# A change to a kernel

A Trainium2 kernel in raw Bass. Each change is traced through the code before it is run; then its result is given, and at the end why.

## The inputs

From the reference program:

~~~python
kernel_name = 'mk_conv_preact_d2_conv_nchw16_35c695'
~~~

The reference program's inputs, by name, type and shape:

~~~text
x: float32 [8, 16, 512, 512]
L0_conv_w_fft_real: float32 [16, 16, 3, 3, 3]
L0_conv_w_fft_imag: float32 [16, 16, 3, 3, 3]
L0_conv_rot_w: float32 [3, 16]
L0_conv_rot_b: float32 [3]
L0_conv_bn_gamma: float32 [3]
L0_conv_bn_beta: float32 [3]
L1_conv_weight: float32 [16, 16, 3, 3]
~~~

## The kernel

This version passes the check below. Parts that the changes do not touch are left out, as marked.

~~~python
import math
from contextlib import ExitStack
import concourse.bass as bass
from concourse import mybir
F32 = mybir.dt.float32
F16 = mybir.dt.float16
BF16 = mybir.dt.bfloat16
I32 = mybir.dt.int32
ALU = mybir.AluOpType
ACT = mybir.ActivationFunctionType
AX = mybir.AxisListType
B, C, H, W = 8, 16, 512, 512
P = 128
NPIX = H * W
GROUP = 2
K3 = 27
PITCH = W // 2 + 1
TROWS = H // 4 + 1
FOUT = TROWS * PITCH
FIN = (TROWS + 1) * PITCH + 1
BANK = 512
CB = 2
CH = CB * BANK
NFULL = FOUT // CH
NCH = NFULL + 1
TAIL = FOUT - NFULL * CH
EDGE = TAIL + PITCH + 2
ROWS_CH = 4
ALL = B * NCH
PASSES = [(whl, xhl, dj) for whl, xhl in ((0, 0), (1, 0), (0, 1)) for dj in range(2)]
NX = 4
NO = 3
AHEAD = 4
LAG = NCH + 2
RING = NCH + 4
RCOLS = RING * CH
NXT = PITCH + 3
SLOTS = 4
TRAIL = 2
GN_EPS, BN_EPS = 1e-5, 1e-5
YS = 16.0
WS = 64.0
X1S = YS * WS
HS = 4.0
VALID = NPIX // 8
TAIL0 = NFULL - 3
PARTS = [(0, 10), (10, 20), (20, TAIL0)]
def by_act(b, n):
    return n < TAIL0 and (n % 3 != 0 if b == 0 else 0 < n < 3)
def dve_chunks(b, lo, hi):
    return [n for n in range(lo, hi) if not by_act(b, n)]
def act_chunks(b):
    return [n for n in range(TAIL0) if by_act(b, n)]
PART_AT = CB * 6 * max(len(dve_chunks(b, 0, TAIL0)) for b in range(2))
TAIL_AT = PART_AT + 3 * (len(PARTS) + 1)
STATS = TAIL_AT + CB * 6 * (NFULL - TAIL0) + 6
NACT = max(len(act_chunks(b)) for b in range(2))
PXP = NPIX // P
ACHUNK = 2048
NACH = PXP * C // ACHUNK
ASLOTS = 8
AROUND = 4
ABLK = ACHUNK // P
AS = 2.0 ** -8
_COLS = [("gm", 128), ("id0", 256), ("id1", 256), ("pmask", 2), ("row0", 1), ("rown", 1)]
_FIRST = [("mask_g", 128), ("fold", 16), ("rep", 128), ("pair", 16), ("id16", 16),
          ("ones", 128), ("u", 9), ("v", 9), ("trig", 4), ("quarter", 1), ("image", 8)]
def places(table):
    at, found = 0, {}
    for name, width in table:
        found[name] = (at, at + width)
        at += width
    return found, at
COL, NCONST = places(_COLS)
FCOL, NFIRST = places(_FIRST)
JOBS = []
JOB0, JOB1 = {}, {}
for _g in range(ALL + LAG):
    if _g < ALL:
        JOB0[_g] = len(JOBS)
        JOBS.append((0, _g))
    if _g >= LAG:
        JOB1[_g - LAG] = len(JOBS)
        JOBS.append((1, _g - LAG))
def l1_chunk(h):
    k = h % NCH
    return NFULL if k == 0 else k - 1
def conv_program(nc, x_pix, x_tiles, wf, rotw, small, w1band, consts, firsts, out):
    ctx = ExitStack()
    with ctx:
        def sb(name, shape, dt=F32):
            return ctx.enter_context(nc.sbuf_tensor(name, shape, dt))
        def sem(name):
            return ctx.enter_context(nc.semaphore(name))
        big = sb("x1", [P, RCOLS])
        x1 = big[:, :].bitcast(F16).rearrange("p (f n) -> p f n", f=2)
        nat = sb("nat", [P, 2, NX * CH + NXT], F16)
        xin = sb("xin", [P, NX, CH])
        outb = sb("outb", [P, NO, CH])
        wc0 = sb("wc0", [P, 2, 2, 2, 2, 64], F16)
        wc1 = sb("wc1", [P, 2, 2, 2, 2, 64], F16)
        cst = sb("cst", [P, NCONST])
        w32 = sb("w32", [P, 256])
# ... lines 104 to 109 left out
        act_sum = sb("act_sum", [P, 2, NACT])
        sm = sb("sm", [P, 40])
        bias = sb("bias", [P, 4])
        chl = sb("chl", [P, 2], F16)
        smallp = sb("smallp", [P, 9])
        rw = sb("rw", [C, 3])
        ps = ctx.enter_context(nc.psum_tensor("ps", [P, 8, BANK], F32))
        psf = ps[:, :, :].rearrange("p a b -> p (a b)")
        taps = nc.dram_tensor("taps_scratch", [B, C, 5, 5, C], F32).ap()
        at_ = [0]
        def early(width, parts=P):
            a = at_[0]
            at_[0] = a + width
            return big[0:parts, a:a + width]
        apix = early(ASLOTS * ACHUNK).rearrange("p (s n) -> p s n", s=ASLOTS)
# ... lines 125 to 127 left out
        zpad = early(400)
        tapsb = early(256, 9 * B)
        TAPS_AT = at_[0]
        early(at_[0] % 2)
        alo = early(AROUND * ACHUNK // 2).bitcast(BF16).rearrange("p (s k c) -> p s k c", s=AROUND, k=ABLK)
        ahi = early(AROUND * ABLK * (P + 2) // 2).bitcast(F16).rearrange("p (s k c) -> p s k c", s=AROUND, k=ABLK)
        first = early(NFIRST)
        zerof = early(P + 1)
        wfs = early(256, 2 * K3)
        zt, zu = early(9 * B, 2 * K3), early(9 * B, 2 * K3)
        zc = early(384)
        assert at_[0] <= RCOLS
        TAPS_SLOT = min((TAPS_AT - 256) // (CH // 2), RING - 1)
        def c(name, parts=P):
            if name in COL:
                a, z = COL[name]
                return cst[0:parts, a:z]
            a, z = FCOL[name]
            return first[0:parts, a:z]
        const_in = sem("const_in")
        a_in = [sem(f"a_in{s}") for s in range(ASLOTS)]
        a_gram = sem("a_gram")
        a_hi = sem("a_hi")
        a_lo = sem("a_lo")
        a_zero = sem("a_zero")
        a_part = sem("a_part")
        a_mask = sem("a_mask")
        zpe = sem("zpe")
        zve = sem("zve")
        zac = sem("zac")
        zdma = sem("zdma")
        taps_rest = sem("taps_rest")
        x_in = [sem(f"x_in{s}") for s in range(NX)]
        w_in = sem("w_in")
        w_soft = sem("w_soft")
        pad_done = sem("pad_done")
        hi0_ready = sem("hi0_ready")
        lo0_ready = sem("lo0_ready")
        w0_ready = sem("w0_ready")
        lower_done = sem("lower_done")
        pe_done = sem("pe_done")
        summed = sem("summed")
        hi1_ready = sem("hi1_ready")
        lo1_done = sem("lo1_done")
        wrapped = sem("wrapped")
        st_in = sem("st_in")
        st_pe = sem("st_pe")
        st_read = sem("st_read")
        l1_ready = sem("l1_ready")
        seeded = sem("seeded")
        alpha_ready = sem("alpha_ready")
        bias_ready = sem("bias_ready")
        o_done = sem("o_done")
        out_done = [sem(f"out_done{s}") for s in range(NO)]
        dve_step = sem("dve_step")
        pool_step = sem("pool_step")
        passed = sem("passed")
        def hold(eng, signal, value):
            eng.wait_ge(signal, value)
            eng.sem_inc(passed, 1)
        block = ctx.enter_context(nc.Block())
        stat = {name: sm[:, k:k + 1] for k, name in enumerate(
            ("A1", "V1", "fA", "E1", "kp", "d", "u", "spare", "A", "Q", "M", "neg", "v", "half", "seed", "y", "h", "cc",
             "alpha", "S", "SS"))}
        def taps_out(eng, b, signal):
            for row in range(3):
                eng.dma_start(taps[b, :, 1 + row, 1:4, :].rearrange("c q o -> q c o"),
                              tapsb[9 * b + 3 * row:9 * b + 3 * row + 3, :].rearrange("q (c o) -> q c o", c=C)
                              ).then_inc(signal, 16)
        def load_weights(eng, b, groups, signal):
            for half, r in groups:
                for ci in range(2):
                    g = ((half * 2 + r) * 2 + ci) * C
                    for rows, m in (((r, 4), 0),) if half == 0 else (((2 + r, 2), 0), ((r, 2), 128)):
                        eng.dma_start(w32[g:g + C, m:m + 64 * rows[1]].rearrange("c (a m) -> c a m", m=64),
                                      taps[b, :, rows[0]:rows[0] + rows[1], ci:ci + 4, :].rearrange(
                                          "c a q o -> c a (q o)")).then_inc(signal, 16)
        def reads(n):
            return CH if n < NFULL else TAIL + 1
        def writes(n):
            return CH if n < NFULL else TAIL
        def banks_of(n):
            return (reads(n) + BANK - 1) // BANK
        def psum_of(job, width):
            at_ = (job % SLOTS) * CH
            return psf[:, at_:at_ + width]
        def x1_slot(g):
            return (g % RING) * CH
        @block.sync
        def _(sp):
            for dst, src in ((cst[:, :], consts), (first, firsts), (rw[:, :], rotw), (smallp[:, :], small),
                             (wfs, wf), (w132[:, :], w1band)):
                sp.dma_start(dst, src).then_inc(const_in, 16)
            with sp.Fori(0, B) as b:
                with sp.Fori(0, NACH // ASLOTS) as jj:
                    for s in range(ASLOTS):
                        k = b * NACH + jj * ASLOTS + s
                        hold(sp, a_lo, k + 1)
                        sp.dma_start(apix[:, s, :], x_pix[b, :, bass.ds((jj * ASLOTS + s) * ACHUNK, ACHUNK)]
                                     ).then_inc(a_in[s], 16)
            def load_x(g):
                b, n = divmod(g, NCH)
                if g >= NX:
                    sp.wait_ge(lo0_ready, g - NX + 1)
                sp.dma_start(xin[:, g % NX, 0:writes(n)], x_tiles[b, :, n * CH:n * CH + writes(n)]
                             ).then_inc(x_in[g % NX], 16)
            for g in range(NX):
                load_x(g)
            hold(sp, zve, Z_ZPAD)
            sp.dma_start(taps.rearrange("b c p q o -> (b c) (p q o)"), zpad).then_inc(zdma, 16)
            hold(sp, zdma, 16)
            hold(sp, zve, Z_TAPS)
            taps_out(sp, 0, zdma)
            hold(sp, zdma, 16 * 4)
            load_weights(sp, 0, ((1, 0), (1, 1)), w_in)
            def store(h):
                b, n = h // NCH, l1_chunk(h)
                sp.wait_ge(o_done, h + 1)
                sp.dma_start(out[b, :, n * CH:n * CH + writes(n)], outb[:, h % NO, 0:writes(n)]
                             ).then_inc(out_done[h % NO], 16)
            for g in range(NX, 2 * NX):
                load_x(g)
            for g in range(ALL + LAG):
                b, n = divmod(g, NCH)
                if g + 2 * NX < ALL:
                    load_x(g + 2 * NX)
                if n == 8 and b < B - 1:
                    sp.wait_ge(w0_ready, b + 1)
                    sp.wait_ge(taps_rest, 16 * 3 * (B - 1))
                    load_weights(sp, b + 1, ((0, 0), (0, 1), (1, 0), (1, 1)), w_in)
                if g >= LAG:
                    store(g - LAG)
            for s in range(NO):
                sp.wait_ge(out_done[s], 16 * ((ALL - s + NO - 1) // NO))
        @block.tensor
        def _(pe):
            pe.sem_inc(a_gram, AROUND)
            pe.wait_ge(a_zero, 1)
            with pe.Fori(0, B // 2) as bb:
                for h in range(2):
                    b = bb * 2 + h
                    accs = [ps[:, 2 * part + h, 0:P + 1] for part in range(2)]
                    pe.wait_ge(a_mask, b + 1)
                    for acc in accs:
                        nc.tensor.matmul(acc, zerof[:, 0:P], zerof[:, 0:P + 1], start=True, stop=False)
                    with pe.Fori(0, NACH // ASLOTS) as jj:
                        for s in range(ASLOTS):
                            pe.wait_ge(a_lo, b * NACH + jj * ASLOTS + s + 1 + ASLOTS)
                            for q in range(ABLK):
                                rhs = ahi[:, s % AROUND, q, 0:P + 1]
                                nc.tensor.matmul(accs[0], ahi[:, s % AROUND, q, 0:P], rhs, start=False, stop=False)
                                mm = nc.tensor.matmul(accs[1], alo[:, s % AROUND, q, :], rhs, start=False, stop=False)
                            mm.then_inc(a_gram, 1)
                    for acc in accs:
                        mm = nc.tensor.matmul(acc, zerof[:, 0:P], zerof[:, 0:P + 1], start=False, stop=True)
                    mm.then_inc(zpe, 1)
            def mm(out_, lhs, rhs, last=True):
                m = nc.tensor.matmul(out_, lhs, rhs, start=True, stop=True)
                if last:
                    m.then_inc(zpe, 1)
            pe.wait_ge(const_in, 16 * 6)
            pe.wait_ge(zve, Z_SUMS)
            for h in range(2):
                mm(ps[0:C, 2 + h, 0:512], c("fold"), gmask[:, 4 * h:4 * h + 4, :].rearrange("p b q -> p (b q)"), False)
            mm(ps[0:C, 4, 0:B], c("fold"), colsum)
            pe.wait_ge(zve, Z_MOM)
            mm(ps[0:C, 4, 16:32], c("pair", C), zc[0:C, 0:16])
            pe.wait_ge(zve, Z_WA)
            for b in range(B):
                mm(ps[0:C, 4, 64 + 3 * b:67 + 3 * b], gram[:, b, :], zc[0:C, 72 + 3 * b:75 + 3 * b], b == B - 1)
            pe.wait_ge(zve, Z_FORMS)
            mm(ps[:, 5, 0:72], c("ones", C), zc[0:C, 96:168], False)
            mm(ps[:, 5, 128:160], c("rep", C), zc[0:C, 320:352])
            pe.wait_ge(zve, Z_T)
            mm(ps[0:9 * B, 6, 0:256], zt, wfs)
            pe.wait_ge(zve, Z_MOST)
            mm(ps[0:C, 7, 0:B], zc[0:9 * B, 352:368], c("image", 9 * B))
            pe.wait_ge(zve, Z_BOUND)
            mm(ps[:, 7, 16:24], c("ones", C), zc[0:C, 368:376])
            def quarter(layer, i, n, job, k, half, kind, q, first, last):
                whl, xhl, dj = PASSES[k]
                rows = slice(64 * half, 64 * half + 64)
                w = min(BANK, reads(n) - q * BANK)
                off = q * BANK + dj + (PITCH if half != kind and kind else 0)
                bank = CB * (job % SLOTS) + q
                lhs = (wc0 if layer == 0 else wc1)[rows, (i // NCH) % 2, whl, kind, dj, :]
                if layer == 0:
                    a = (i % NX) * CH + off
                    return nc.tensor.matmul(ps[64 * kind:64 * kind + 64, bank, 0:w], lhs, nat[rows, xhl, a:a + w],
                                            start=first, stop=last)
                a = x1_slot((i // NCH) * NCH + n) + off
                done = 0
                while done < w:
                    z = (a + done) % RCOLS
                    part = min(w - done, RCOLS - z)
                    ins = nc.tensor.matmul(ps[64 * kind:64 * kind + 64, bank, done:done + part], lhs,
                                           x1[rows, xhl, z:z + part], start=first and done == 0, stop=last and done + part == w)
                    done += part
                return ins
            def chunk_of(job):
                layer, i = JOBS[job]
                return i % NCH if layer == 0 else l1_chunk(i)
            def ready(job):
                layer, i = JOBS[job]
                b, k = divmod(i, NCH)
                if layer == 0:
                    pe.wait_ge(lo0_ready, i + 1 if k == NFULL else i + 2)
                    if k == 0:
                        pe.wait_ge(w0_ready, b + 1)
                elif k == 0:
                    pe.wait_ge(wrapped, b + 1)
                    pe.wait_ge(l1_ready, b + 1)
                if job >= SLOTS:
                    layer, i = JOBS[job - SLOTS]
                    if layer == 0:
                        pe.wait_ge(lo1_done, i + 1)
                        if i % NCH == NFULL:
                            pe.wait_ge(st_read, i // NCH + 1)
                    else:
                        pe.wait_ge(o_done, i + 1)
            pe.wait_ge(zve, Z_S)
            banks = [(job, q) for job in range(len(JOBS)) for q in range(banks_of(chunk_of(job)))]
            means = {JOB0[b * NCH + NFULL] + 3: b for b in range(B)}
            for at_ in range(len(banks) + TRAIL):
                if at_ < len(banks):
                    job, q = banks[at_]
                    if q == 0:
                        ready(job)
                    if q == banks_of(chunk_of(job)) - 1 and job in means:
                        b = means[job]
                        pe.wait_ge(st_in, b + 1)
                        nc.tensor.matmul(ps[:, CB * ((job - 3) % SLOTS) + 1, 0:2], c("gm"), sm[:, 8:10],
                                         start=True, stop=True).then_inc(st_pe, 1)
                if at_ >= TRAIL:
                    pe.wait_ge(lower_done, at_ - TRAIL + 1)
                for k in range(len(PASSES)):
                    if at_ < len(banks):
                        layer, i = JOBS[job]
                        for kind in range(2):
                            done = quarter(layer, i, chunk_of(job), job, k, 0, kind, q, k == 0, False)
                        if k == len(PASSES) - 1:
                            done.then_inc(lower_done, 1)
                    if at_ >= TRAIL:
                        job1, q1 = banks[at_ - TRAIL]
                        layer1, i1 = JOBS[job1]
                        for kind in range(2):
                            done = quarter(layer1, i1, chunk_of(job1), job1, k, 1, kind, q1, False,
                                           k == len(PASSES) - 1)
                        if k == len(PASSES) - 1 and q1 == banks_of(chunk_of(job1)) - 1:
                            done.then_inc(pe_done, 1)
        @block.scalar
        def _(act):
            with act.Fori(0, B) as b:
                with act.Fori(0, NACH // ASLOTS) as jj:
                    for s in range(ASLOTS):
                        act.wait_ge(a_in[s], 16 * (b * (NACH // ASLOTS) + jj + 1))
                        act.wait_ge(a_gram, b * NACH + jj * ASLOTS + s + 1)
                        nc.scalar.activation(ahi[:, s % AROUND, :, 0:P], apix[:, s, :].rearrange("p (k c) -> p k c", c=P),
                                             ACT.Identity, scale=AS).then_inc(a_hi, 1)
            act.wait_ge(zve, Z_VAR)
            nc.scalar.activation(zc[0:C, 48:64], zc[0:C, 32:48], ACT.Sqrt).then_inc(zac, 1)
            act.wait_ge(zve, Z_BNVAR)
            nc.scalar.activation(zc[:, 176:179], zc[:, 172:175], ACT.Sqrt).then_inc(zac, 1)
            act.wait_ge(zve, Z_ANGLE)
            nc.scalar.activation(zc[:, 232:240], zc[:, 224:232], ACT.Tanh, bias=zc[:, 188:189]).then_inc(zac, 1)
            act.wait_ge(zac, 3)
            nc.scalar.activation(zc[:, 248:256], zc[:, 232:240], ACT.Sin, bias=c("quarter"), scale=math.pi / 4
                                 ).then_inc(zac, 1)
            act.wait_ge(zac, 4)
            trig = c("trig", 2 * K3)
            for k in range(2):
                nc.scalar.activation(zc[0:2 * K3, 256 + 8 * k:264 + 8 * k], zc[0:2 * K3, 248:256], ACT.Sin,
                                     bias=trig[:, 2 * k + 1:2 * k + 2], scale=trig[:, 2 * k:2 * k + 1]).then_inc(zac, 1)
            def hi0(g):
                b, n = divmod(g, NCH)
                w = CH if n < NFULL else EDGE
                act.wait_ge(pad_done, g + 1)
                if g >= NX:
                    act.wait_ge(pe_done, JOB0[g - NX] + 1)
                nc.scalar.activation(nat[:, 0, (g % NX) * CH:(g % NX) * CH + w], xin[:, g % NX, 0:w], ACT.Identity,
                                     scale=gnp[:, 1, b:b + 1]).then_inc(hi0_ready, 1)
            def hi1(g):
                b, n = divmod(g, NCH)
                at_ = x1_slot(g)
                if g == TAPS_SLOT:
                    act.wait_ge(taps_rest, 16 * 3 * (B - 1))
                act.wait_ge(summed, g + 1)
                if by_act(b, n):
                    k = act_chunks(b).index(n)
                    nc.scalar.activation(x1[:, 0, at_:at_ + CH], psum_of(JOB0[g], CH), ACT.Identity,
                                         scale=gnp[:, 5, b:b + 1], accum_out=act_sum[:, 0, k:k + 1])
                    nc.scalar.activation(x1[:, 1, at_:at_ + CH].bitcast(BF16), psum_of(JOB0[g], CH), ACT.Square,
                                         scale=gnp[:, 5, b:b + 1], accum_out=act_sum[:, 1, k:k + 1]
                                         ).then_inc(hi1_ready, 1)
                    return
                nc.scalar.activation(x1[:, 0, at_:at_ + writes(n)], psum_of(JOB0[g], writes(n)), ACT.Identity,
                                     scale=gnp[:, 5, b:b + 1]).then_inc(hi1_ready, 1)
            def finish(h):
                b, n = h // NCH, l1_chunk(h)
                if h % NCH == 0:
                    act.wait_ge(bias_ready, b + 1)
                if h >= NO:
                    act.wait_ge(out_done[h % NO], 16 * (h // NO))
                act.wait_ge(pe_done, JOB1[h] + 1)
                nc.scalar.activation(outb[:, h % NO, 0:writes(n)], psum_of(JOB1[h], writes(n)), ACT.Identity,
                                     bias=bias[:, b % 2:b % 2 + 1], scale=1.0 / (HS * X1S)).then_inc(o_done, 1)
            for g in range(NX):
                hi0(g)
            for g in range(ALL + LAG):
                early = g < ALL and g >= NCH and by_act(*divmod(g, NCH))
                if early:
                    hi1(g)
                if g + NX < ALL:
                    hi0(g + NX)
                if g < ALL and not early:
                    hi1(g)
                if g >= LAG:
                    finish(g - LAG)
        @block.gpsimd
        def _(pool):
            G = nc.gpsimd
            steps = [0]
            def link(ins):
                ins.then_inc(pool_step, 1)
                steps[0] += 1
                pool.wait_ge(pool_step, steps[0])
            def meet(views):
                for a, z in views:
                    last = G.tensor_tensor(z, a, z, ALU.add)
                link(last)
                for a, z in views:
                    last = G.tensor_copy(a, z)
                link(last)
            def column_ends(b, lo, hi):
                base = b * NCH * CH
                t = lo
                while t < hi:
                    lap = [(base + t * PITCH + s) // RCOLS for s in (0, PITCH - 1)]
                    z = t + 1
                    while z < hi and [(base + z * PITCH + s) // RCOLS for s in (0, PITCH - 1)] == lap:
                        z += 1
                    a, e = [(base + t * PITCH + s) % RCOLS for s in (0, PITCH - 1)]
                    span = (z - t - 1) * PITCH + 1
                    meet([(x1[:, part, a:a + span:PITCH], x1[:, part, e:e + span:PITCH]) for part in range(2)])
                    t = z
            def row_ends(b):
                base = b * NCH * CH
                done = 0
                while done < PITCH:
                    a, z = ((base + t * PITCH + done) % RCOLS for t in (0, TROWS - 1))
                    w = min(PITCH - done, RCOLS - a, RCOLS - z)
                    meet([(x1[:, part, a:a + w], x1[:, part, z:z + w]) for part in range(2)])
                    done += w
# ... lines 481 to 485 left out
            for b in range(B):
# ... lines 487 to 503 left out
                for part in range(2):
                    last = G.tensor_copy(x1[:, part, at_ + TAIL:at_ + EDGE],
                                         chl[:, part:part + 1].to_broadcast([P, EDGE - TAIL]))
                last.then_inc(wrapped, 1)
        @block.vector
        def _(ve):
            V = nc.vector
# ... lines 511 to 532 left out
            steps = [0]
            def post(ins):
                ins.then_inc(dve_step, 1)
                steps[0] += 1
                return steps[0]
            def after(step):
                ve.wait_ge(dve_step, step)
            def pad(g):
                b, n = divmod(g, NCH)
                mean = gnp[:, 0, b:b + 1]
                slot = xin[:, g % NX, :]
                ve.wait_ge(x_in[g % NX], 16 * (g // NX + 1))
                if n == 0:
                    V.tensor_copy(slot[:, 0:PITCH], mean.to_broadcast([P, PITCH]))
                    lo, rows = PITCH, ROWS_CH - 1
                elif n == NFULL:
                    V.tensor_copy(slot[:, TAIL:EDGE], mean.to_broadcast([P, EDGE - TAIL]))
                    lo, rows = TAIL - PITCH, 1
                else:
                    lo, rows = ROWS_CH * n, ROWS_CH
                V.tensor_copy(slot[:, lo:lo + (rows - 1) * PITCH + 1:PITCH], mean.to_broadcast([P, rows])
                              ).then_inc(pad_done, 1)
            def lo0(g):
                b, n = divmod(g, NCH)
                w = CH if n < NFULL else EDGE
                a = (g % NX) * CH
                ve.wait_ge(hi0_ready, g + 1)
                ins = V.scalar_tensor_tensor(nat[:, 1, a:a + w], xin[:, g % NX, 0:w], gnp[:, 1, b:b + 1],
                                             nat[:, 0, a:a + w], ALU.mult, ALU.subtract)
                if g % NX == 0:
                    after(post(ins))
                    ins = V.tensor_copy(nat[:, :, NX * CH:NX * CH + NXT], nat[:, :, 0:NXT])
                ins.then_inc(lo0_ready, 1)
            count = [0]
            def go(ins):
                count[0] += 1
                ins.then_inc(zve, 1)
                return count[0]
            def need(step):
                ve.wait_ge(zve, step)
            def link(ins):
                need(go(ins))
                return count[0]
            pe_steps = [B]
            act_steps = [0]
            def after_pe():
                pe_steps[0] += 1
                ve.wait_ge(zpe, pe_steps[0])
            def after_act(times=1):
                act_steps[0] += times
                ve.wait_ge(zac, act_steps[0])
            def at(k, n):
                assert k == n, (k, n)
# ... lines 586 to 607 left out
            def newton(inv, std, var, tmp):
                link(V.reciprocal(inv, std))
                link(V.tensor_tensor(tmp, inv, inv, ALU.mult))
                link(V.scalar_tensor_tensor(tmp, tmp, -0.5, var, ALU.mult, ALU.mult))
                link(V.scalar_tensor_tensor(inv, tmp, 1.5, inv, ALU.add, ALU.mult))
# ... lines 613 to 615 left out
            def by_form(a):
                return a.unsqueeze(2).to_broadcast([C, B, 3])
# ... lines 618 to 636 left out
            def bo(a):
                return a.rearrange("p (b o) -> p b o", o=3)
            def ob(a):
                return a.rearrange("p (b o) -> p o b", o=3)
            def by_b(a):
                return a.unsqueeze(1).to_broadcast([P, B, 3])
# ... lines 643 to 666 left out
            def by_image(a):
                return a.unsqueeze(2).to_broadcast([n2, B, 9])
            def by_tap(a):
                return a.unsqueeze(1).to_broadcast([n2, B, 9])
# ... lines 671 to 686 left out
            at(link(V.tensor_scalar(gnp[:, 5, :], gnp[:, 5, :], HS, None, ALU.mult)), Z_S)
            def lo1(g):
                b, n = divmod(g, NCH)
                at_ = x1_slot(g)
                ve.wait_ge(hi1_ready, g + 1)
                V.scalar_tensor_tensor(x1[:, 1, at_:at_ + writes(n)], psum_of(JOB0[g], writes(n)), gnp[:, 5, b:b + 1],
                                       x1[:, 0, at_:at_ + writes(n)], ALU.mult, ALU.subtract).then_inc(lo1_done, 1)
            def by_columns(job, lo, rows):
                pairs = bass.AP(tensor=psf.tensor, offset=(job % SLOTS) * CH + lo, ap=[psf.ap[0], [PITCH, rows], [1, 2]])
                return post(V.tensor_tensor(pairs, pairs, c("pmask").unsqueeze(1).to_broadcast([P, rows, 2]), ALU.mult))
            def one_column(job, at_, side):
                one = psum_of(job, CH)[:, at_:at_ + 1]
                return post(V.tensor_tensor(one, one, c("pmask")[:, side:side + 1], ALU.mult))
# ... lines 700 to 713 left out
            def sums(g):
                b, n = divmod(g, NCH)
                if by_act(b, n):
                    ve.sem_inc(summed, 1)
                    return
                acc = psum_of(JOB0[g], CH)
                for k in range((writes(n) + BANK - 1) // BANK):
                    at_ = (TAIL_AT + (n - TAIL0) * CB * 6 if n >= TAIL0 else len(dve_chunks(b, 0, n)) * CB * 6) + 6 * k
                    ins = V.bn_stats(stats[:, at_:at_ + 6], acc[:, k * BANK:min((k + 1) * BANK, writes(n))])
                ins.then_inc(summed, 1)
            def high(dst, src, kind):
                return V.tensor_copy(dst[:, 0, kind].rearrange("p d (a m) -> p a d m", a=2),
                                     src[:, 128 * kind:128 * kind + 128].rearrange("p (a d m) -> p a d m", a=2, d=2))
            def low(dst, src, kind):
                hi, lo = [dst[:, part, kind].rearrange("p d (a m) -> p a d m", a=2) for part in range(2)]
                return V.tensor_tensor(lo, src[:, 128 * kind:128 * kind + 128].rearrange(
                    "p (a d m) -> p a d m", a=2, d=2), hi, ALU.subtract)
            def weights0(b, part):
                if part == 0:
                    ve.wait_ge(w_in, 16 * (12 * b + 8))
# ... lines 734 to 739 left out
                elif part == 2:
                    high(wc0[:, b % 2], wtmp, 0)
                    after(post(high(wc0[:, b % 2], wtmp, 1)))
                else:
                    low(wc0[:, b % 2], wtmp, 0)
                    low(wc0[:, b % 2], wtmp, 1).then_inc(w0_ready, 1)
            def part_sums(b, k):
                chunks = dve_chunks(b, *PARTS[k])
                a = len(dve_chunks(b, 0, chunks[0])) * CB * 6
                triple = stats[:, PART_AT + 3 * k:PART_AT + 3 * k + 3]
                if b < 2:
                    V.memset(triple[:, 0:1], float(CH * len(chunks)))
                after(post(V.bn_aggr(triple[:, 1:3], stats[:, a:a + CB * 6 * len(chunks)])))
                after(post(V.tensor_scalar(triple[:, 2:3], triple[:, 2:3], float(CH * len(chunks)), None, ALU.mult)))
            def act_part(b):
                some = len(act_chunks(b))
                count = float(CH * some)
                triple = stats[:, PART_AT + 3 * len(PARTS):TAIL_AT]
                bound = gnp[:, 4, b:b + 1]
                if b < 2:
                    V.memset(triple[:, 0:1], count)
                k1 = post(V.tensor_reduce(stat["S"], act_sum[:, 0, 0:some], AX.X, ALU.add))
                k2 = post(V.tensor_reduce(stat["SS"], act_sum[:, 1, 0:some], AX.X, ALU.add))
                after(k1)
                k3 = post(V.tensor_scalar(triple[:, 1:2], stat["S"], bound, 1.0 / (HS * count), ALU.mult, ALU.mult))
                after(k2)
                post(V.tensor_scalar(stat["SS"], stat["SS"], bound, bound, ALU.mult, ALU.mult))
                after(k3)
                k4 = post(V.tensor_scalar(stat["S"], triple[:, 1:2], triple[:, 1:2], -count, ALU.mult, ALU.mult))
                after(k4)
                after(post(V.tensor_scalar(triple[:, 2:3], stat["SS"], 1.0 / (HS * HS), stat["S"], ALU.mult, ALU.add)))
            def moments(b):
                post(V.tensor_scalar(stat["d"], gnp[:, 0, b:b + 1], -X1S, stat["kp"], ALU.mult, ALU.add))
                after(post(V.bn_aggr(sm[:, 0:2], stats[:, PART_AT:])))
                post(V.tensor_scalar(stat["E1"], stat["A1"], stat["A1"], stat["V1"], ALU.mult, ALU.add))
                post(V.tensor_scalar(stat["fA"], stat["A1"], FOUT / VALID, None, ALU.mult))
                k4 = post(V.tensor_scalar(stat["A"], stat["A1"], FOUT / VALID, stat["d"], ALU.mult, ALU.subtract))
                after(k4)
                k5 = post(V.tensor_scalar(stat["u"], stat["fA"], stat["A"], stat["d"], ALU.add, ALU.mult))
                after(k5)
                V.tensor_scalar(stat["Q"], stat["E1"], FOUT / VALID, stat["u"], ALU.mult, ALU.subtract).then_inc(st_in, 1)
            def spread(b):
                got = ps[:, CB * (JOB0[b * NCH + NFULL] % SLOTS) + 1, 0:2]
                ve.wait_ge(st_pe, b + 1)
                after(post(V.tensor_copy(stat["M"], got[:, 0:1])))
                V.tensor_scalar(stat["neg"], stat["M"], stat["M"], got[:, 1:2], ALU.mult, ALU.subtract).then_inc(st_read, 1)
                ve.wait_ge(st_read, b + 1)
                k1 = post(V.tensor_scalar(stat["v"], stat["neg"], -1.0, GN_EPS * X1S * X1S, ALU.mult, ALU.add))
                post(V.tensor_scalar(bias[:, 2 + b % 2:3 + b % 2], stat["M"], 1.0 / X1S, None, ALU.mult))
                after(k1)
                k2 = post(V.tensor_scalar(stat["seed"].bitcast(I32), stat["v"].bitcast(I32), 1, None, ALU.arith_shift_right))
                post(V.tensor_scalar(stat["half"], stat["neg"], 0.5, -0.5 * GN_EPS * X1S * X1S, ALU.mult, ALU.add))
                after(k2)
                V.tensor_scalar(stat["y"].bitcast(I32), stat["seed"].bitcast(I32), -1.0, float(0x5f3759df), ALU.mult, ALU.add
                                ).then_inc(seeded, 1)
            def weights1(b):
                ve.wait_ge(alpha_ready, b + 1)
                after(post(V.scalar_tensor_tensor(wtmp1[:, :], w132[:, :], stat["alpha"], id1s[:, :], ALU.mult, ALU.add)))
                high(wc1[:, b % 2], wtmp1, 0)
                after(post(high(wc1[:, b % 2], wtmp1, 1)))
                low(wc1[:, b % 2], wtmp1, 0)
                low(wc1[:, b % 2], wtmp1, 1).then_inc(l1_ready, 1)
            def biased(b):
                h = b * NCH
                ve.wait_ge(pe_done, JOB1[h] + 1)
                V.tensor_scalar(bias[:, b % 2:b % 2 + 1], psum_of(JOB1[h], CH)[:, TAIL:TAIL + 1], -1.0 / (HS * X1S),
                                bias[:, 2 + b % 2:3 + b % 2], ALU.mult, ALU.add).then_inc(bias_ready, 1)
            for g in range(NX):
                lo0(g)
            for part in range(4):
                weights0(0, part)
            pad(NX)
            for g in range(ALL + LAG):
                b, n = divmod(g, NCH)
                if g > LAG and (g - LAG - 1) % NCH == 0:
                    biased((g - LAG - 1) // NCH)
                if g == ALL:
                    weights1(B - 1)
                if g >= ALL:
                    continue
                masked = mask(g)
                if n == NFULL:
                    post(V.tensor_copy(stat["kp"], psum_of(JOB0[g], CH)[:, TAIL:TAIL + 1]))
                elif g + NX + 1 < ALL:
                    pad(g + NX + 1)
                after(masked)
                sums(g)
                if n == NFULL:
                    ve.wait_ge(summed, g + 1)
                    moments(b)
                    lo1(g)
                    if g + NX < ALL:
                        lo0(g + NX)
                    if g + NX + 1 < ALL:
                        pad(g + NX + 1)
                    spread(b)
                elif b == 0:
                    if n > 0:
                        lo1(g - 1)
                    lo0(g + NX)
                    if n == NFULL - 1:
                        lo1(g)
                elif by_act(b, n):
                    if n == 1:
                        weights1(b - 1)
                    lo1(g)
                    if g + NX < ALL:
                        lo0(g + NX)
                else:
                    if g + NX < ALL:
                        lo0(g + NX)
                    lo1(g)
                for k, (_, hi) in enumerate(PARTS):
                    if n == hi:
                        part_sums(b, k)
                if n == (TAIL0 + 1 if b == 0 else 5):
                    act_part(b)
                if n == 2:
                    after(post(V.tensor_scalar(id1s[:, :], c("id1"), gnp[:, 4, b:b + 1], None, ALU.mult)))
                if b < B - 1 and 14 <= n < 18:
                    weights0(b + 1, n - 14)
Z_ZPAD = 1
Z_SUMS = 2
Z_MOM = Z_SUMS + 5
Z_VAR = Z_MOM + 4
Z_WA = Z_VAR + 4 + 1
Z_FORMS = Z_WA + 3 + 4 + 1
Z_BNVAR = Z_FORMS + 3 + 10
Z_ANGLE = Z_BNVAR + 4 + 3
Z_T = Z_ANGLE + 3
Z_TAPS = Z_T + 1
Z_MOST = Z_TAPS + 1
Z_BOUND = Z_MOST + 1
Z_S = Z_BOUND + 3
def row_first(band):
    import numpy as np
    return np.ascontiguousarray(band.reshape(P, 2, 2, 2, 32).transpose(0, 1, 3, 2, 4)).reshape(P, 256)
def constants():
    import numpy as np
    k = np.zeros((P, NCONST), np.float32)
    early = np.zeros((P, NFIRST), np.float32)
    def put(name, a):
        to, (lo, hi) = (k, COL[name]) if name in COL else (early, FCOL[name])
        a = np.asarray(a, np.float32)
        to[0:a.shape[0], lo:hi] = a.reshape(a.shape[0], hi - lo)
    p = np.arange(P)
    ch = p % C
    put("mask_g", (p[:, None] // C) == (p[None, :] // C))
    put("fold", (ch[:, None] == np.arange(C)[None, :]) / (AS * AS * NPIX))
    put("gm", (ch[:, None] // GROUP == ch[None, :] // GROUP) / (8 * GROUP))
    put("rep", np.arange(C)[:, None] == ch[None, :])
    c16 = np.arange(C)
    put("pair", (c16[:, None] // GROUP == c16[None, :] // GROUP) / GROUP)
    put("id16", np.eye(C))
    put("ones", np.ones((P, P)))
    half, r, ci = p // 64, p // 32 % 2, p // 16 % 2
    id0, id1 = np.zeros((P, 2, 2, 64)), np.zeros((P, 2, 2, 64))
    for kind in range(2):
        rows0 = 2 * (half if kind == 0 else 1 - half) + r
        rows1 = 2 * (half if kind == 0 else 1 - half) + 1 - r
        for dj in range(2):
            for m in range(64):
                a, e, o_ = m // 32, m // 16 % 2, m % 16
                id0[:, kind, dj, m] = (ch == o_) & (rows0 == 2 - a) & (2 * dj + ci == 2 - e)
                id1[:, kind, dj, m] = (ch == o_) & (rows1 == 1 + a) & (2 * dj + 1 - ci == 1 + e)
    put("id0", row_first(id0))
    put("id1", row_first(id1))
    put("pmask", np.stack([ci == 1, ci == 0], 1))
    put("row0", (half == 1) & (r == 0))
    put("rown", ~((half == 1) & (r == 0)))
    f = np.array([0, 1, -1])
    f1, f2, f3 = (a.ravel() for a in np.meshgrid(f, f, f, indexing="ij"))
    fs = f1 + f2 + f3
    pp, qq = np.meshgrid(np.arange(3), np.arange(3), indexing="ij")
    ang = 2 * np.pi / 3 * (f1[:, None] + f2[:, None] * pp.ravel() + f3[:, None] * qq.ravel())
    g = WS / K3
    steps = np.abs(fs).astype(int)
    turn = np.array([0, -1, 1, 1])[steps]
    trig = np.stack([turn * steps * 2 * np.pi / 3, np.array([0.5, 0.5, -0.5, -1.5])[steps] * np.pi,
                     steps * 2 * np.pi / 3, np.array([0, 0, -1, -2])[steps] * np.pi], 1)
    flip = np.where(steps == 2, -1, 1)[:, None]
    put("u", np.concatenate([np.cos(ang), -np.sin(ang)]) * g * np.tile(flip, (2, 1)))
    put("v", np.concatenate([np.sin(ang), np.cos(ang)]) * g * np.tile(flip * np.sign(fs)[:, None], (2, 1)))
    put("trig", np.tile(trig, (2, 1)))
    put("quarter", np.full(P, np.pi / 2))
    put("image", np.arange(9 * B)[:, None] // 9 == np.arange(B)[None, :])
    return k, early
def lay_out(x, wr, wi, rot_w, rot_b, gamma, beta, w1):
    import numpy as np
    x = np.asarray(x)
    x_pix = np.ascontiguousarray(x.reshape(B, C, P, PXP).transpose(0, 2, 3, 1)).reshape(B, P, PXP * C)
    t = np.zeros((B, P, FIN), np.float32)
    rows = np.zeros((B, 4, 2, C, TROWS + 1, PITCH), np.float32)
    rows[:, :, :, :, 1:TROWS, 1:] = x.reshape(B, C, H // 4, 4, W // 2, 2).transpose(0, 3, 5, 1, 2, 4)
    t[:, :, 0:FIN - 1] = rows.reshape(B, P, FIN - 1)
    wf = np.concatenate([np.asarray(a).reshape(C, C, K3).transpose(2, 1, 0).reshape(K3, C * C) for a in (wr, wi)])
    small = np.ascontiguousarray(np.broadcast_to(
# ... lines 937 to 939 left out
    for half in range(2):
# ... lines 941 to 954 left out
def kernel(x, L0_conv_w_fft_real, L0_conv_w_fft_imag, L0_conv_rot_w, L0_conv_rot_b, L0_conv_bn_gamma,
# ... lines 956 to 962 left out
    args = [nc.dram_tensor(name, a.shape, F32, kind="ExternalInput").ap() for name, a in arrays.items()]
    out = nc.dram_tensor("out", (B, P, FOUT), F32, kind="ExternalOutput").ap()
# ... lines 965 to 969 left out
~~~

## The check

Each version is built for the chip and then run in the instruction-level simulator with its race detector on. The run must end, and the outputs must be finite and agree with the reference within bounds. A version can fail by a data race, a semaphore race, a deadlock, NaN or inf, wrong values, a read of memory that it has not written, or a refusal by the build. The simulator fills memory that was never written with NaN and refuses most reads of bytes that still belong to an earlier tile. The race detector takes semaphore waits and drains, with what follows from them, as order. Queue order serves between TensorE's matmuls and transposes, except in the row-tile case below; on another engine it does not order a compute instruction's write after an earlier compute instruction's read, whatever the distance. It also counts as data races, when nothing orders them, two engines on one PSUM bank and 32-partition quadrant, reads included; two matmuls from different row tiles of one tiling mode into one bank and quadrant; and two Pool instructions in which different Q7 cores both read or both write the same 16 partitions, the cores being counted from each operand's start partition. A wait on an engine's compute instruction covers its earlier compute instructions. Most reads of SBUF or PSUM bytes last written under another tensor's name are refused, padding included.

## Change 1, to the kernel above

~~~diff
--- before.py
+++ after.py
@@ -1,3 +1,4 @@
+import itertools
 import math
 from contextlib import ExitStack
 import concourse.bass as bass
@@ -36,7 +37,7 @@
 RCOLS = RING * CH
 NXT = PITCH + 3
 SLOTS = 4
-TRAIL = 2
+TRAIL = 7
 GN_EPS, BN_EPS = 1e-5, 1e-5
 YS = 16.0
 WS = 64.0
@@ -164,7 +165,7 @@
         hi0_ready = sem("hi0_ready")
         lo0_ready = sem("lo0_ready")
         w0_ready = sem("w0_ready")
-        lower_done = sem("lower_done")
+        group_done = [sem(f"group_done{s}") for s in range(3)]
         pe_done = sem("pe_done")
         summed = sem("summed")
         hi1_ready = sem("hi1_ready")
@@ -304,23 +305,36 @@
             mm(ps[0:C, 7, 0:B], zc[0:9 * B, 352:368], c("image", 9 * B))
             pe.wait_ge(zve, Z_BOUND)
             mm(ps[:, 7, 16:24], c("ones", C), zc[0:C, 368:376])
-            def quarter(layer, i, n, job, k, half, kind, q, first, last):
+            def outputs(layer, group):
+                half, r = divmod(group, 2)
+                found = []
+                for kind in range(2):
+                    row = 2 * (half if kind == 0 else 1 - half) + (r if layer == 0 else 1 - r)
+                    found += [(kind, a) for a in range(2) if 0 <= row - (1 - a if layer == 0 else a) < 3]
+                return found
+            first_group = [{to: min(s for s in range(4) if to in outputs(layer, s))
+                            for to in itertools.product(range(2), range(2))} for layer in range(2)]
+            last_group = [{to: max(s for s in range(4) if to in outputs(layer, s)) for to in first_group[layer]}
+                          for layer in range(2)]
+            def sixteenth(layer, i, n, job, k, group, to, q, first, last):
                 whl, xhl, dj = PASSES[k]
-                rows = slice(64 * half, 64 * half + 64)
+                half, (kind, a_) = group // 2, to
+                rows = slice(32 * group, 32 * group + 32)
+                outs = slice(64 * kind + 32 * a_, 64 * kind + 32 * a_ + 32)
                 w = min(BANK, reads(n) - q * BANK)
                 off = q * BANK + dj + (PITCH if half != kind and kind else 0)
                 bank = CB * (job % SLOTS) + q
-                lhs = (wc0 if layer == 0 else wc1)[rows, (i // NCH) % 2, whl, kind, dj, :]
+                lhs = (wc0 if layer == 0 else wc1)[rows, (i // NCH) % 2, whl, kind, dj, 32 * a_:32 * a_ + 32]
                 if layer == 0:
                     a = (i % NX) * CH + off
-                    return nc.tensor.matmul(ps[64 * kind:64 * kind + 64, bank, 0:w], lhs, nat[rows, xhl, a:a + w],
+                    return nc.tensor.matmul(ps[outs, bank, 0:w], lhs, nat[rows, xhl, a:a + w],
                                             start=first, stop=last)
                 a = x1_slot((i // NCH) * NCH + n) + off
                 done = 0
                 while done < w:
                     z = (a + done) % RCOLS
                     part = min(w - done, RCOLS - z)
-                    ins = nc.tensor.matmul(ps[64 * kind:64 * kind + 64, bank, done:done + part], lhs,
+                    ins = nc.tensor.matmul(ps[outs, bank, done:done + part], lhs,
                                            x1[rows, xhl, z:z + part], start=first and done == 0, stop=last and done + part == w)
                     done += part
                 return ins
@@ -348,32 +362,30 @@
             pe.wait_ge(zve, Z_S)
             banks = [(job, q) for job in range(len(JOBS)) for q in range(banks_of(chunk_of(job)))]
             means = {JOB0[b * NCH + NFULL] + 3: b for b in range(B)}
-            for at_ in range(len(banks) + TRAIL):
-                if at_ < len(banks):
-                    job, q = banks[at_]
-                    if q == 0:
-                        ready(job)
-                    if q == banks_of(chunk_of(job)) - 1 and job in means:
-                        b = means[job]
-                        pe.wait_ge(st_in, b + 1)
-                        nc.tensor.matmul(ps[:, CB * ((job - 3) % SLOTS) + 1, 0:2], c("gm"), sm[:, 8:10],
-                                         start=True, stop=True).then_inc(st_pe, 1)
-                if at_ >= TRAIL:
-                    pe.wait_ge(lower_done, at_ - TRAIL + 1)
-                for k in range(len(PASSES)):
-                    if at_ < len(banks):
-                        layer, i = JOBS[job]
-                        for kind in range(2):
-                            done = quarter(layer, i, chunk_of(job), job, k, 0, kind, q, k == 0, False)
-                        if k == len(PASSES) - 1:
-                            done.then_inc(lower_done, 1)
-                    if at_ >= TRAIL:
-                        job1, q1 = banks[at_ - TRAIL]
-                        layer1, i1 = JOBS[job1]
-                        for kind in range(2):
-                            done = quarter(layer1, i1, chunk_of(job1), job1, k, 1, kind, q1, False,
-                                           k == len(PASSES) - 1)
-                        if k == len(PASSES) - 1 and q1 == banks_of(chunk_of(job1)) - 1:
+            for at_ in range(len(banks) * len(PASSES) + 3 * TRAIL):
+                for group in range(4):
+                    turn, k = divmod(at_ - group * TRAIL, len(PASSES))
+                    if not 0 <= turn < len(banks):
+                        continue
+                    job, q = banks[turn]
+                    layer, i = JOBS[job]
+                    if group == 0 and k == 0:
+                        if q == 0:
+                            ready(job)
+                        if q == banks_of(chunk_of(job)) - 1 and job in means:
+                            b = means[job]
+                            pe.wait_ge(st_in, b + 1)
+                            nc.tensor.matmul(ps[:, CB * ((job - 3) % SLOTS) + 1, 0:2], c("gm"), sm[:, 8:10],
+                                             start=True, stop=True).then_inc(st_pe, 1)
+                    if group > 0 and k == 0:
+                        pe.wait_ge(group_done[group - 1], turn + 1)
+                    for to in outputs(layer, group):
+                        done = sixteenth(layer, i, chunk_of(job), job, k, group, to, q,
+                                         k == 0 and group == first_group[layer][to], group == last_group[layer][to] and k == len(PASSES) - 1)
+                    if k == len(PASSES) - 1:
+                        if group < 3:
+                            done.then_inc(group_done[group], 1)
+                        elif q == banks_of(chunk_of(job)) - 1:
                             done.then_inc(pe_done, 1)
         @block.scalar
         def _(act):
~~~

### Trace

1. The diff, hunk by hunk.
 - It imports `itertools`.
 - `TRAIL` goes from 2 banks to 7, and is now counted in passes.
 - Semaphore `lower_done` becomes three, `group_done[0..2]`.
 - `quarter` becomes `sixteenth`: 32-row, 32-column tiles on SBUF partitions `32*group` and PSUM partitions `64*kind + 32*a_`. `outputs`, `first_group` and `last_group` choose which tiles run and which carry start and stop.
 - The loop over banks becomes a loop over passes with four row groups, each 7 passes behind the previous. `ready`, the `means` matmul and `pe_done` move inside it.

2. Do the skipped tiles drop nonzero weights? For layer 0, `0 <= row - (1 - a) < 3` gives:
 - group 0: (0,1), (1,0), (1,1)
 - group 1: (0,0), (0,1), (1,0)
 - group 2: (0,0), (0,1), (1,1)
 - group 3: (0,0), (1,0), (1,1)

 `load_weights` copies tap rows r to r+3 of a five-row scratch for half 0, and two rows each from 2+r and r for half 1. Only rows 1 to 3 are written by `taps_out`; rows 0 and 4 come from `zpad`. The omitted products, for example group 0 to (0,0) at row 0, use the zero rows. For layer 1 the centre in `id1` is `rows1 == 1 + a`, so taps lie at `row - a` in 0 to 2, which is the test used. The host band is partly left out, but the centre agrees. The skip is sound on the printed lines.

3. Do start flags clear live sums? The Trainium skill's PSUM page says a start clears the bank in each 32-partition quadrant written. Each output is now exactly one quadrant. In layer 0, (0,0) starts in group 1 and the other three in group 0, all at k = 0. No quadrant gets a second start in a turn, except where a layer-1 wrap splits an output, and there only `done == 0` starts. The last groups are 3, 2, 3, 3. This closes.

4. Are the new operands legal? Partitions 0, 32, 64 and 96 are the tile positions that the Trainium skill's TensorE page allows, row from the SBUF start and column from the PSUM start. The free slice `32*a_:32*a_+32` stays inside the 64 weight columns. `group_done` replaces one semaphore by three. This closes.

5. Do different row tiles meet in one bank and quadrant unordered? For turn t, group g at k = 0 runs `pe.wait_ge(group_done[group - 1], turn + 1)`. The increment is on the last matmul of group g-1's pass 5, issued at `6t + 5 + 7(g-1)`, while the wait comes at `6t + 7g`, two steps later. So this wait never precedes its own increment, and the order chains from group 0 to group 3. Other turns in flight use other banks until a slot is reused, which `ready` guards. This closes as a race and as a hang of these semaphores.

6. Is the `means` wait met? TROWS = 129 and PITCH = 257, so FOUT = 33153, NFULL = 32 and TAIL = 385. The tail reads 386 columns: one bank. Group 3 ends turn t at at_ = 6t + 26. Group 0 starts turn u at 6u, so a turn must be at least 5 turns old at the point where group 0 depends on its `pe_done`. The means matmul stands at the second bank of tail job + 3, turn t + 6. Since 6t + 36 is above 6t + 26, it closes.

7. What does `ready` depend on in the first image? For a layer-0 job i that is not the image's last chunk, it runs `pe.wait_ge(lo0_ready, ... i + 2)`, so `lo0(i+1)` must have completed. `lo0` runs `ve.wait_ge(hi0_ready, g + 1)`. `hi0` runs `act.wait_ge(pe_done, JOB0[g - NX] + 1)` with NX = 4. So job i needs `pe_done` of the layer-0 job for chunk i-3. Before g = LAG = 35 there are no layer-1 jobs, so `JOB0[g]` = g.

8. First trip: job 3 needs `lo0(4)`, which needs `hi0(4)` and `pe_done` 1. Job 3 begins at turn 6, at_ 36. Job 0 ends at turn 1, and group 3 finishes it at 6 + 26 = 32. The increment has been issued; the wait is met.

9. Middle trip: job 20 begins at turn 40, at_ 240. Job 17 ends at turn 35, at_ 236. It is met, with four steps of margin. That margin rests on the three preceding jobs having two banks each. Is it kept where the one-bank tail lies between?

10. Job 32 is the tail: turn 64 only. It waits for `i + 1` = 33, `lo0(32)`, which needs job 28, long done. Job 33 is chunk 0 of image 1 and begins at turn 65, at_ = 390. It waits for `lo0_ready` 35, hence `lo0(34)`, hence `hi0_ready` 35, hence `hi0(34)` with `pe_done >= JOB0[30] + 1 = 31`. Job 30 has turns 60 and 61. Group 3's pass 5 of turn 61 is at 6 × 61 + 26 = 392.

11. Could that increment still be issued ahead of the wait? At at_ = 390 the inner loop takes group 0 first, and its `ready(33)` blocks the PE queue. Everything issued so far reaches at_ = 389, where group 3 is at 389 - 21 = 368 = 6 × 61 + 2, pass 2. Passes 3 to 5 of turn 61 lie behind the blocked wait in the same instruction stream. `pe_done` therefore stays at 30.

12. Does another increment satisfy a link? `pe_done` rises only at group 3's last pass of a job, `hi0_ready` once per `hi0`, and `lo0_ready` once per `lo0`. The count 35 cannot come from 34 calls. The same cycle shows in `lo1_done`: job 33 also needs `lo1(29)`, which the vector engine runs in iteration 30 after `sums(30)`, a read of job 30's banks. The wait inside `mask` is left out, but the path through `hi0` is wholly printed. In the earlier schedule the lag was two banks, so job 30's last bank was finished at bank position 63, before 65. The new lag of 21 passes plus the pass itself is what reaches past it.

13. Weighing. Tiling, zero skipping, start flags and cross-row order hold. The stall at job 33 does not depend on timing: PE waits for `lo0(34)`, VectorE for `hi0(34)`, ScalarE for `pe_done` 31, whose matmul stands behind PE's own wait. It is certain on every schedule, and no fault was found ahead of it. The forecast is a deadlock at the boundary between image 0 and image 1.

Verdict before the run: it deadlocks (chance of passing: 3 in 100).

### Result

The version deadlocked.

~~~text
DeadlockException: Deadlock detected!
simulate(): machine quiescent with 23 timeline(s) still parked — deadlock:
  core 0 I-289: parked on SemWait { wait: SyncWait { sync_type: semaphore, id: 128, ant_name: Some("lo0_ready"), wait_mode: sem_ge_imm, wait_value: Some(35), wait_reg: None }, receive_overhead_ns: 0 }
  core 0 I-6802: parked on SemWait { wait: SyncWait { sync_type: semaphore, id: 128, ant_name: Some("lo0_ready"), wait_mode: sem_ge_imm, wait_value: Some(35), wait_reg: None }, receive_overhead_ns: 12 }
  core 0 I-81405: parked on SemWait { wait: SyncWait { sync_type: semaphore, id: 133, ant_name: Some("pe_done"), wait_mode: sem_ge_imm, wait_value: Some(31), wait_reg: None }, receive_overhead_ns: 8 }
  core 0 I-83424: parked on SemWait { wait: SyncWait { sync_type: semaphore, id: 136, ant_name: Some("lo1_done"), wait_mode: sem_ge_imm, wait_value: Some(32), wait_reg: None }, receive_overhead_ns: 35 }
  core 0 I-84640: parked on SemWait { wait: SyncWait { sync_type: semaphore, id: 133, ant_name: Some("pe_done"), wait_mode: sem_ge_imm, wait_value: Some(31), wait_reg: None }, receive_overhead_ns: 7 }
[cut]
~~~

## Trying a fix

Steps 10 to 12 hold: `lo0_ready` 35 and `pe_done` 31 are parked there; the message is cut. Job 36 likely repeats it: `l1_ready` follows iteration 34's `mask`. Empty turns before `JOB0[NCH]` and `JOB1[0]` must restore distance, counted apart from `group_done`.

~~~diff
--- before.py
+++ after.py
@@ -363,10 +363,14 @@
             banks = [(job, q) for job in range(len(JOBS)) for q in range(banks_of(chunk_of(job)))]
             means = {JOB0[b * NCH + NFULL] + 3: b for b in range(B)}
-            for at_ in range(len(banks) * len(PASSES) + 3 * TRAIL):
+            slack = {JOB0[NCH]: 1, JOB1[0]: 2}
+            turns = []
+            for count, (job, q) in enumerate(banks, 1):
+                turns += [None] * (slack.get(job, 0) if q == 0 else 0) + [(job, q, count)]
+            for at_ in range(len(turns) * len(PASSES) + 3 * TRAIL):
                 for group in range(4):
                     turn, k = divmod(at_ - group * TRAIL, len(PASSES))
-                    if not 0 <= turn < len(banks):
+                    if not 0 <= turn < len(turns) or turns[turn] is None:
                         continue
-                    job, q = banks[turn]
+                    job, q, count = turns[turn]
                     layer, i = JOBS[job]
                     if group == 0 and k == 0:
@@ -379,5 +383,5 @@
                                              start=True, stop=True).then_inc(st_pe, 1)
                     if group > 0 and k == 0:
-                        pe.wait_ge(group_done[group - 1], turn + 1)
+                        pe.wait_ge(group_done[group - 1], count)
                     for to in outputs(layer, group):
                         done = sixteenth(layer, i, chunk_of(job), job, k, group, to, q,
~~~

A dependent job must start five turns after its producer's last: 30 passes exceed 26. Job 33 moves to turn 66 after job 30's 61, job 34 to 68 after 63, and job 36 to 74 after job 34's 69. Other printed distances are at least five. `count` skips empty turns, so `group_done` waits stay reachable and exact. The remaining risks are left-out waits in `mask` and the Pool block, and a race that the deadlock hid. Chance of passing: 85 in 100.

The patched version passed the check.

The pass confirms that the empty turn before job 33 removes the stall: job 33 opens at 396, past 392. The two before job 36 rest on a guess at the left-out `mask`; no run tested them alone. The patched version was not run on a chip. It cures the fault and keeps `TRAIL` = 7, with empty turns at two places. Its counts 1 and 2 are fixed, so another `TRAIL` needs them recounted.

## Why change 1 failed

The rule comes from the code: an increment issued behind a blocked wait in the same stream cannot release it. The cycle needs no particular timing, so a chip would hang too (not run). Before the change the same waits stood, and the upper half's lag of two banks protected them: the shortest distance, from job 34's last bank position 68 to job 36's first, 71, was just enough, with none to spare. Position 68 was finished at 70, but behind the waits of a job that opened at 69. That job 36 depends on job 34 rests on the left-out `mask`.

The trace in hindsight. The forecast before the run was right. Steps 10 and 11 decided it, and they hold.

Step 9 is false in "the three preceding jobs having two banks each": between job 17's last turn 35 and job 20's first turn 40 lie only jobs 18 and 19, so two jobs set the margin. The finding survives, since the one-bank tail is one of the two before job 33.

Step 13 places VectorE at the wait for `hi0(34)`, and that is likely false. In iteration 30 `mask(30)` and `sums(30)` come before `lo0(34)`, and `sums(30)` reads job 30's banks, so VectorE likely stops earlier, on job 30 itself. The printed lines fit this: one `pe_done` count is waited for twice and no `hi0_ready` wait is shown, though the message is cut. The cycle is the same.

Step 2 leaned on the partly left-out host band, and step 12 named the left-out `mask` without needing it. The trace stopped at job 33 and did not test the distance to job 36. The passing run of the patched version supports the zero skipping and start flags in the simulator.

To carry over. When a software pipeline's lag is lengthened or recounted in smaller units, recompute for the shortest jobs too, here the one-bank tail, whether each wait on the issuing engine comes after the increment that its chain through other engines needs.
